# A change to a kernel

A Trainium2 kernel in Tile for eight cores. Each change is traced through the code before it is run; then its result is given, and at the end why.

## The inputs

From the reference program:

~~~python
kernel_name = 'mk_seq_preln_d1_jaxref_r8_388b5b'
_drawn_inputs = setup_float32
def setup_float32(seed: int=0):
    np.random.seed(seed)
    _w = jnp.asarray
    def _L0_attn_setup():
        import jax, jax.numpy as jnp
        import numpy as np
        B, T, D = (4, 512, 128)
        def _rmsnorm(y, w):
            return y * jax.lax.rsqrt(jnp.mean(y * y, axis=-1, keepdims=True) + 1e-06) * w
        key = jax.random.key(0)
        ks = jax.random.split(key, 6)
        std = np.sqrt(2.0 / D).astype(np.float32)
        return {'x': jax.random.normal(ks[0], (B, T, D), dtype=jnp.float32), 'Wr': jax.random.normal(ks[1], (D, D), dtype=jnp.float32) * std, 'Wk': jax.random.normal(ks[2], (D, D), dtype=jnp.float32) * std, 'Wv': jax.random.normal(ks[3], (D, D), dtype=jnp.float32) * std, 'Wo': jax.random.normal(ks[4], (D, D), dtype=jnp.float32) * std, 'decay': jnp.ones((D,), dtype=jnp.float32) * 0.99, 'ln_w': jnp.ones((D,), dtype=jnp.float32)}
    _L0_attn_in = _L0_attn_setup()
    def _L0_ffn_setup():
        import jax, jax.numpy as jnp
        import numpy as np
        NUM_EXPERTS = 8
        IN_FEATURES = 128
        HIDDEN_FEATURES = 512
        GATE_DIM = 16
        EPS = 0.0001
        key = jax.random.key(0)
        ks = jax.random.split(key, 7)
        hidden_states = jax.random.normal(ks[0], (1, 256, IN_FEATURES), dtype=jnp.float32)
        wg_red = jax.random.normal(ks[1], (GATE_DIM, IN_FEATURES), dtype=jnp.float32) * 0.02
        wg = jax.random.normal(ks[2], (NUM_EXPERTS, GATE_DIM), dtype=jnp.float32)
        w1 = jax.random.uniform(ks[3], (NUM_EXPERTS, IN_FEATURES, HIDDEN_FEATURES), dtype=jnp.float32)
        b1 = jax.random.uniform(ks[4], (NUM_EXPERTS, HIDDEN_FEATURES), dtype=jnp.float32)
        w2 = jax.random.uniform(ks[5], (NUM_EXPERTS, HIDDEN_FEATURES, IN_FEATURES), dtype=jnp.float32)
        b2 = jax.random.uniform(ks[6], (NUM_EXPERTS, IN_FEATURES), dtype=jnp.float32)
        return {'hidden_states': hidden_states, 'wg_red': wg_red, 'wg': wg, 'w1': w1, 'b1': b1, 'w2': w2, 'b2': b2}
    _L0_ffn_in = _L0_ffn_setup()
    _d = {'L0_attn_x': _L0_attn_in['x'], 'L0_attn_Wr': _L0_attn_in['Wr'], 'L0_attn_Wk': _L0_attn_in['Wk'], 'L0_attn_Wv': _L0_attn_in['Wv'], 'L0_attn_Wo': _L0_attn_in['Wo'], 'L0_attn_decay': _L0_attn_in['decay'], 'L0_attn_ln_w': _L0_attn_in['ln_w'], 'L0_ffn_wg_red': _L0_ffn_in['wg_red'], 'L0_ffn_wg': _L0_ffn_in['wg'], 'L0_ffn_w1': _L0_ffn_in['w1'], 'L0_ffn_b1': _L0_ffn_in['b1'], 'L0_ffn_w2': _L0_ffn_in['w2'], 'L0_ffn_b2': _L0_ffn_in['b2']}
    _x0 = _d['L0_attn_x']
    _d['L0_attn_x'] = jax.random.normal(jax.random.fold_in(jax.random.key(0), 1), (4, 1024, 128), dtype=_x0.dtype)
    del _x0
    return _d
def setup_float32(seed=0):
    import zlib
    import numpy as np
    out = dict(_drawn_inputs(seed))
    spreads = {'L0_attn_decay': (0.9900000095367432, 0.2), 'L0_attn_ln_w': (1.0, 0.6)}
    factors = {'L0_ffn_b1': 8.0, 'L0_ffn_b2': 8.0}
    for name, (base, spread) in spreads.items():
        noise = np.random.default_rng([zlib.crc32(name.encode()), seed]).standard_normal(out[name].shape)
        drawn = base * np.exp(spread * noise) if base else spread * noise
        out[name] = jnp.asarray(drawn.astype(out[name].dtype))
    for name, factor in factors.items():
        out[name] = (out[name] * factor).astype(out[name].dtype)
    return out
def setup_inputs():
    return {k: jnp.asarray(v).astype(jnp.bfloat16) for k, v in setup_float32(0).items()}
~~~

## The kernel

This version passes the check below.

~~~python
import numpy as np
from concourse.libnrt import PhysicalAddress, get_dma_mask_from_physical, logical_to_physical_core_id
from concourse import bass, mybir
F32 = mybir.dt.float32
F16 = mybir.dt.float16
BF16 = mybir.dt.bfloat16
I32 = mybir.dt.int32
ALU = mybir.AluOpType
ACT = mybir.ActivationFunctionType
AX = mybir.AxisListType
ENG = mybir.EngineType
def input_shard_spec():
    return {"L0_attn_x": (("core_a", "core_b"), "hbm", None)}
def kernel(tc, ins, outs):
    nc = tc.nc
    out = outs[0]
    V, S, T, G = nc.vector, nc.scalar, nc.tensor, nc.gpsimd
    LNEXP, EXPTANH, GELU = "natural_log_exp_and_others", "exp_and_others", "gelu_and_others"
    with tc.sbuf_pool(name="sb", bufs=1) as sb, tc.psum_pool(name="ps", bufs=1) as ps:
        def tile(shape, dt, name):
            return sb.tile(shape, dt, name=name)
        B = ps.tile([128, 8, 512], F32, name="B")
        BH = B[:].bitcast(BF16)
        x = tile([128, 4, 128], BF16, "x")
        W = {n: tile([128, 128], BF16, n) for n in ("Wk", "Wv", "Wr", "Wo")}
        dl = tile([128, 2], BF16, "dl")
        wgT = tile([16, 8], BF16, "wgT")
        wgr = tile([16, 128], BF16, "wgr")
        b1n = tile([128, 512], BF16, "b1n")
        b2s = tile([8, 128], BF16, "b2s")
        w1 = tile([128, 8, 512], BF16, "w1")
        w2 = tile([128, 8, 4, 128], BF16, "w2")
        def load_w1(es):
            nc.sync.dma_start(out=w1[:, es, :], in_=ins["L0_ffn_w1"][es, :, :].rearrange("e d h -> d e h"))
        def load_w2(es):
            nc.sync.dma_start(out=w2[:, es, :, :], in_=ins["L0_ffn_w2"][es, :, :].rearrange("e (p c) d -> p e c d", c=4))
        S.preload_act_table_set(LNEXP)
        nc.sync.dma_start(out=x[:], in_=ins["L0_attn_x"][:, :, :].flatten().rearrange("(p i d) -> p i d", p=128, i=4))
        nc.scalar.dma_start(out=dl[:, 0:1], in_=ins["L0_attn_decay"][:].rearrange("(p o) -> p o", o=1))
        nc.sync.dma_start(out=W["Wk"][:], in_=ins["L0_attn_Wk"][:, :])
        nc.scalar.dma_start(out=W["Wv"][:], in_=ins["L0_attn_Wv"][:, :])
        nc.scalar.dma_start(out=W["Wr"][:], in_=ins["L0_attn_Wr"][:, :])
        nc.sync.dma_start(out=wgT[:], in_=ins["L0_ffn_wg"][:, :].rearrange("e g -> g e"))
        nc.sync.dma_start(out=wgr[:], in_=ins["L0_ffn_wg_red"][:, :])
        nc.sync.dma_start(out=W["Wo"][:], in_=ins["L0_attn_Wo"][:, :])
        nc.sync.dma_start(out=dl[:, 1:2], in_=ins["L0_attn_ln_w"][:].rearrange("(p o) -> p o", o=1))
        load_w1(slice(0, 4))
        load_w1(slice(4, 8))
        load_w2(slice(0, 4))
        for g in range(4):
            nc.sync.dma_start(out=b1n[32 * g : 32 * g + 8, :], in_=ins["L0_ffn_b1"][:, :])
        nc.sync.dma_start(out=b2s[:], in_=ins["L0_ffn_b2"][:, :])
        spid = nc.sync.partition_id()
        allr = tile([128, 8, 512], BF16, "allr")
        every = tile([128, 8], F32, "every")
        cc_block = tc.collective(replica_groups=[list(range(8))], shared_outs=[every[:], allr[:]], sems=5)
        cc = cc_block.__enter__()
        sched = tc.manual_schedule(engines={ENG.Activation, ENG.DVE, ENG.PE, ENG.Pool})
        sched.__enter__()
        ident = tile([128, 128], BF16, "ident")
        V.memset(ident[:], 0.0)
        warm = tile([128, 512], BF16, "warm")
        V.memset(warm[:], 0.0)
        ones8 = tile([128, 128], BF16, "ones8")
        V.memset(ones8[:], 8.0)
        G.affine_select(out=ident[:], in_=ident[:], compare_op=ALU.not_equal, fill=1.0, base=0, pattern=[[-1, 128]], channel_multiplier=1)
        tcol = tile([128, 512], F32, "tcol")
        G.iota(tcol[:], pattern=[[1, 4], [4, 128]], base=0, channel_multiplier=0, allow_small_or_imprecise_dtypes=True)
        U8 = tile([128, 128], BF16, "U8")
        G.affine_select(out=U8[:], in_=ones8[:], compare_op=ALU.is_gt, fill=0.0, base=0, pattern=[[1, 128]], channel_multiplier=-1)
        prio = tile([128, 4, 8], F32, "prio")
        G.iota(prio[:], pattern=[[0, 4], [-1, 8]], base=8, channel_multiplier=0, allow_small_or_imprecise_dtypes=True)
        eC = tile([128, 4, 8], BF16, "eC")
        G.iota(eC[:], pattern=[[0, 4], [1, 8]], base=0, channel_multiplier=0, allow_small_or_imprecise_dtypes=True)
        io512 = tile([128, 512], F16, "io512")
        G.iota(io512[:], pattern=[[1, 8], [8, 64]], base=0, channel_multiplier=0, allow_small_or_imprecise_dtypes=True)
        iov = tile([128, 32], F16, "iov")
        G.iota(iov[:], pattern=[[8, 32]], base=0, channel_multiplier=0, allow_small_or_imprecise_dtypes=True)
        slot = tile([128, 4], F32, "slot")
        for q in range(2):
            G.iota(slot[64 * q : 64 * q + 64, :], pattern=[[2, 4]], base=q, channel_multiplier=8, allow_small_or_imprecise_dtypes=True)
        slotv = tile([128, 2], F32, "slotv")
        for q in range(4):
            G.iota(slotv[32 * q : 32 * q + 32, :], pattern=[[4, 2]], base=512 + q, channel_multiplier=8, allow_small_or_imprecise_dtypes=True)
        crall = tile([128, 72], F32, "crall")
        V.memset(crall[:], 0.0)
        V.memset(crall[:, 9:72:20], 1.0)
        V.memset(crall[:, 17:72:18], 512.0)
        crt = tile([128, 9], F32, "crt")
        pid = V.partition_id()
        V.tensor_copy(crt[:].unsqueeze(1), crall[:].rearrange("p (r f) -> p r f", r=8)[:, bass.ds(pid, 1), :])
        eps = tile([128, 3], F32, "eps")
        V.memset(eps[:, 0:1], 1e-5)
        V.memset(eps[:, 1:2], 4e-6)
        V.memset(eps[:, 2:3], 1.0)
        o16 = tile([16, 128], F32, "o16")
        V.memset(o16[:], 1.0)
        onec = tile([128, 1], BF16, "onec")
        V.memset(onec[:], 1.0 / 128.0)
        avg = tile([128, 128], F32, "avg")
        V.memset(avg[:], 1.0 / 128.0)
        g3 = tile([128, 25], BF16, "g3")
        V.memset(g3[:, 24:25], 1.0 / 128.0)
        ovmp = tile([128, 12], BF16, "ovmp")
        V.memset(ovmp[:], 0.0)
        def warm_up(n, cols=512, bank=7):
            for _ in range(n):
                T.matmul(B[:, bank, 0:cols], lhsT=warm[:, 0:128], rhs=warm[:, 0:cols], start=True, stop=True)
        def rsqrt(out_ap, in_ap, bias, nm, scale=1.0):
            t = tile(list(out_ap.shape), F32, "ln_" + nm)
            S.activation(t[:], in_ap, ACT.Ln, bias=bias, scale=scale)
            S.activation(out_ap, t[:], ACT.Exp, scale=-0.5)
        st1 = tile([128, 4, 6], F32, "st1")
        mv1 = tile([128, 4, 2], F32, "mv1")
        ld = tile([128, 4], F32, "ld")
        for i in range(2):
            V.bn_stats(st1[:, i, :], x[:, i, :])
        V.tensor_scalar(ld[:, 0:1], dl[:, 0:1], -1.0, 40.0, ALU.mult, ALU.min)
        for i in range(2, 4):
            V.bn_stats(st1[:, i, :], x[:, i, :])
        for i in range(4):
            V.bn_aggr(mv1[:, i, :], st1[:, i, :])
        S.activation(ld[:, 1:2], ld[:, 0:1], ACT.Exp)
        S.activation(ld[:, 2:3], ld[:, 1:2], ACT.Ln, bias=eps[:, 2:3])
        rstd1 = tile([128, 4], F32, "rstd1")
        rsqrt(rstd1[:], mv1[:, :, 1], eps[:, 0:1], "1")
        lgd = ld[:, 3:4]
        sc = tile([128, 2], F32, "sc")
        V.tensor_scalar(lgd, ld[:, 2:3], -1.0, float(np.log(np.float32(1e-7))), ALU.mult, ALU.max)
        wg2 = tile([16, 8], F32, "wg2")
        V.tensor_tensor(wg2[:], wgT[:], wgT[:], ALU.mult)
        V.tensor_scalar(sc[:, 1:2], lgd, crt[:, 8:9], float(np.log(1e10)), ALU.mult, ALU.add)
        xn_ps = [BH[:, bk, 0:256].rearrange("p (i f) -> p i f", i=2) for bk in (1, 6)]
        xr_ps = BH[:, 1, 512:1024].rearrange("p (i f) -> p i f", i=4)
        wT_ps = BH[:, 0, 0:512].rearrange("p (j f) -> p j f", j=4)
        warm_up(4)
        for i in range(4):
            T.transpose(xr_ps[:, i, :], x[:, i, :], ident[:])
        warm_up(1, 128)
        T.transpose(wT_ps[:, 0, :], W["Wk"][:], ident[:])
        warm_up(1)
        T.transpose(wT_ps[:, 1, :], W["Wv"][:], ident[:])
        warm_up(1)
        wT = tile([128, 3, 128], BF16, "wT")
        V.tensor_copy(wT[:, 0:2, :], wT_ps[:, 0:2, :])
        T.matmul(B[:, 5, 0:8], lhsT=o16[:], rhs=wg2[:], start=True, stop=True)
        T.transpose(wT_ps[:, 2, :], W["Wr"][:], ident[:])
        T.matmul(B[:, 5, 8:16], lhsT=wgr[:], rhs=wgT[:], start=True, stop=True)
        gi = tile([128, 8], F32, "gi")
        gi2 = tile([128, 8], F32, "gi2")
        xn = tile([128, 4, 128], BF16, "xn")
        xc = tile([128, 4, 128], F32, "xc")
        for hh in (1, 0):
            hs_ = slice(2 * hh, 2 * hh + 2)
            G.tensor_tensor(xc[:, hs_, :], x[:, hs_, :], mv1[:, hs_, 0:1].to_broadcast([128, 2, 128]), ALU.subtract)
            if hh == 1:
                G.tensor_tensor(xn[:, hs_, :], xc[:, hs_, :], rstd1[:, hs_].unsqueeze(2).to_broadcast([128, 2, 128]), ALU.mult)
        sel2 = tile([8, 8, 64], BF16, "sel2")
        sel2v = tile([8, 8, 32], BF16, "sel2v")
        G.tensor_copy(sel2[:], ident[0:8, 0:8].unsqueeze(2).to_broadcast([8, 8, 64]))
        G.tensor_copy(sel2v[:], ident[0:8, 0:8].unsqueeze(2).to_broadcast([8, 8, 32]))
        ones = tile([128, 128], BF16, "ones")
        G.memset(ones[:], 1.0)
        g10 = tile([128, 512], F32, "g10")
        S.activation(g10[:], tcol[:], ACT.Exp, bias=sc[:, 1:2], scale=lgd)
        S.activation(sc[:, 0:1], lgd, ACT.Exp)
        xnT = [tile([128, 256], BF16, f"xnT{hh}") for hh in range(2)]
        kg = tile([128, 512], F32, "kg")
        kv = tile([128, 128, 4], F32, "kv")
        g0 = tile([128, 8], F32, "g0")
        gc = tile([128, 8], F32, "gc")
        fh = [slice(256 * hh, 256 * hh + 256) for hh in range(2)]
        KB, VB = (2, 4), (3, 6)
        warm_up(1, 128)
        for hh in range(2):
            for i in (2 * hh, 2 * hh + 1):
                if hh == 0:
                    V.tensor_scalar(xn[:, i, :], x[:, i, :], mv1[:, i, 0:1], rstd1[:, i : i + 1], ALU.subtract, ALU.mult)
                T.transpose(xn_ps[hh][:, i % 2, :], xn[:, i, :], ident[:])
            if hh == 0:
                V.tensor_copy(wT[:, 2, :], wT_ps[:, 2, :])
            V.tensor_copy(xnT[hh][:], xn_ps[hh].rearrange("p i f -> p (i f)"))
            if hh == 0:
                V.tensor_scalar(gi[:], B[:, 5, 0:8], 1e-8, None, ALU.max)
                rsqrt(gi2[:], gi[:], 0.0, "gi")
                S.preload_act_table_set(EXPTANH)
        for hh in range(2):
            T.matmul(B[:, KB[hh], 0:256], lhsT=wT[:, 0, :], rhs=xnT[hh][:], start=True, stop=True)
            T.matmul(B[:, VB[hh], 0:256], lhsT=wT[:, 1, :], rhs=xnT[hh][:], start=True, stop=True)
        for hh in range(2):
            T.matmul(B[:, 7, fh[hh]], lhsT=wT[:, 2, :], rhs=xnT[hh][:], start=True, stop=True)
        for hh in range(2):
            V.scalar_tensor_tensor(kg[:, fh[hh]], g10[:, fh[hh]], 1.0, B[:, KB[hh], 0:256], ALU.min, ALU.mult)
            if hh == 0:
                V.tensor_tensor(g0[:], B[:, 5, 8:16], gi2[:], ALU.mult)
        T.matmul(B[:, 5, 16:24], lhsT=avg[:], rhs=g0[:], start=True, stop=True)
        T.transpose(wT_ps[:, 3, :], W["Wo"][:], ident[:])
        r_ps = B[:, 7, :]
        warm_up(4, bank=2)
        for hh in range(2):
            V.tensor_tensor(
                kv[:].rearrange("d p i -> d i p")[:, 2 * hh : 2 * hh + 2, :], kg[:, fh[hh]].rearrange("d (i p) -> d i p", i=2),
                B[:, VB[hh], 0:256].rearrange("d (i p) -> d i p", i=2), ALU.mult,
            )
            if hh == 0:
                V.tensor_tensor(gc[:], g0[:], B[:, 5, 16:24], ALU.subtract)
        gr = tile([128, 2, 8], F32, "gr")
        G.tensor_copy(g3[:, 0:8], gc[:])
        G.tensor_tensor(gr[:, 0, :], gc[:], g3[:, 0:8], ALU.subtract)
        G.tensor_copy(g3[:, 8:16], gr[:, 0, :])
        G.tensor_tensor(gr[:, 1, :], gr[:, 0, :], g3[:, 8:16], ALU.subtract)
        G.tensor_copy(g3[:, 16:24], gr[:, 1, :])
        G.tensor_scalar(eC[:], eC[:], 1.0 / 1024.0, None, ALU.mult)
        lnw = tile([128, 1], F32, "lnw")
        G.tensor_copy(lnw[:], dl[:, 1:2])
        st = tile([128, 128, 4], F32, "st")
        V.tensor_tensor_scan(
            st[:].rearrange("d p i -> d (p i)"), sc[:, 0:1].to_broadcast([128, 512]),
            kv[:].rearrange("d p i -> d (p i)"), 0.0, ALU.mult, ALU.add,
        )
        mine = tile([128, 1], F32, "mine")
        V.tensor_copy(mine[:], st[:, 127, 3:4])
        V.memset(w2[0:1, 4, 0, 0:1], 0.0)
        th = tile([128, 512], F32, "th")
        S.activation(th[:], r_ps, ACT.Tanh, scale=0.5)
        Edec = tile([128, 512], F32, "Edec")
        S.activation(Edec[:], tcol[:], ACT.Exp, bias=lgd, scale=lgd)
        xrT = tile([128, 4, 128], BF16, "xrT")
        S.copy(xrT[:], xr_ps)
        rE = tile([128, 512], F32, "rE")
        V.scalar_tensor_tensor(rE[:], th[:], 1.0, Edec[:], ALU.add, ALU.mult)
        inc = cc.remote_dma_broadcast_einops(every[:].unsqueeze(2), mine[:], remote_sem=cc.sems[0], repeat="R p f -> S p R f")
        cc.wait_inc(cc.sems[0], inc, acquire=[every[:]])
        load_w2(slice(4, 8))
        T.matmul(B[:, 5, 32:57], lhsT=W["Wo"][:], rhs=g3[:], start=True, stop=True)
        for i in range(4):
            for q in range(3):
                T.matmul(B[:, 5, 64 + 8 * i : 72 + 8 * i], lhsT=xrT[:, i, :], rhs=g3[:, 8 * q : 8 * q + 8], start=q == 0, stop=q == 2)
        warm_up(6, bank=2)
        for g in range(4):
            T.matmul(B[:, 4, 128 * g : 128 * g + 128], lhsT=sel2[:, 2 * g : 2 * g + 2, :].rearrange("k q s -> k (q s)"), rhs=b2s[:], start=True, stop=True)
        for g in range(2):
            T.matmul(B[:, 1, 128 * g : 128 * g + 128], lhsT=sel2v[:, 4 * g : 4 * g + 4, :].rearrange("k q s -> k (q s)"), rhs=b2s[:], start=True, stop=True)
        y1 = tile([128, 512], F32, "y1")
        V.scalar_tensor_tensor(
            y1[:].rearrange("d (i p) -> d i p", i=4), th[:].rearrange("d (i p) -> d i p", i=4), 1.0,
            st[:].rearrange("d p i -> d i p"), ALU.add, ALU.mult,
        )
        hs = tile([128, 25], F32, "hs")
        S.copy(hs[:], B[:, 5, 32:57])
        xg = tile([128, 4, 8], F32, "xg")
        S.copy(xg[:].rearrange("p i e -> p (i e)"), B[:, 5, 64:96])
        S.preload_act_table_set(LNEXP)
        rhsO = tile([128, 146], BF16, "rhsO")
        h9 = tile([128, 2, 9], F32, "h9")
        G.tensor_tensor(h9[:, 0, 0:8], hs[:, 0:8], hs[:, 8:16], ALU.add)
        G.tensor_copy(h9[:, 0, 8:9], hs[:, 24:25])
        G.tensor_tensor(h9[:, 0, 0:8], h9[:, 0, 0:8], hs[:, 16:24], ALU.add)
        G.tensor_tensor(h9[:, 1, :], h9[:, 0, :], lnw[:].to_broadcast([128, 9]), ALU.mult)
        G.tensor_copy(rhsO[:, 128:137], h9[:, 1, :])
        G.tensor_tensor(rhsO[:, 137:146], h9[:, 1, :], rhsO[:, 128:137], ALU.subtract)
        junk = tile([128, 8], F32, "junk")
        carry = tile([128, 1], F32, "carry")
        V.tensor_tensor(junk[:], every[:], crt[:, 0:8], ALU.mult)
        V.tensor_reduce(carry[:], junk[:], AX.X, ALU.add)
        V.tensor_scalar(rhsO[:, 0:128], wT_ps[:, 3, :], hs[:, 24:25], lnw[:], ALU.subtract, ALU.mult)
        y = tile([128, 4, 128], BF16, "y")
        for hh in range(2):
            V.scalar_tensor_tensor(y[:, 2 * hh : 2 * hh + 2, :].rearrange("d i p -> d (i p)"), rE[:, 256 * hh : 256 * hh + 256], carry[:], y1[:, 256 * hh : 256 * hh + 256], ALU.mult, ALU.add)
        b2bc = tile([128, 4, 128], F32, "b2bc")
        b2v = tile([128, 2, 128], F32, "b2v")
        V.tensor_copy(b2bc[:].rearrange("p g d -> p (g d)"), B[:, 4, :])
        V.tensor_copy(b2v[:].rearrange("p g d -> p (g d)"), B[:, 1, 0:256])
        ysq = tile([128, 4, 128], BF16, "ysq")
        ms_ps = B[:, 6, 0:4]
        for hh in range(2):
            S.activation(ysq[:, 2 * hh : 2 * hh + 2, :], y[:, 2 * hh : 2 * hh + 2, :], ACT.Square)
        for i in range(4):
            T.matmul(ms_ps[:, i : i + 1], lhsT=ysq[:, i, :], rhs=onec[:], start=True, stop=True)
        ov = B[:, 2:4, 0:274].rearrange("p b (i n) -> p b i n", i=2)
        for i in range(4):
            o_i = ov[:, i // 2, i % 2, :]
            T.matmul(o_i[:, 128:137], lhsT=y[:, i, :], rhs=rhsO[:, 128:137], start=True, stop=False)
            T.matmul(o_i[:, 128:137], lhsT=y[:, i, :], rhs=rhsO[:, 137:146], start=False, stop=True)
            T.matmul(o_i[:, 0:128], lhsT=y[:, i, :], rhs=rhsO[:, 0:128], start=True, stop=True)
        rs = tile([128, 4], F32, "rs")
        rsqrt(rs[:], ms_ps, eps[:, 1:2], "rms")
        HB = ((0, 1, 4, 5), (2, 3, 7, 6))
        def b1c(g, c):
            return b1n[32 * g : 32 * g + 8, :].rearrange("e (p c) -> e c p", c=4)[:, c, :]
        def bias1(h):
            for c in range(4):
                for g in range(4):
                    T.matmul(
                        B[:, HB[h][g], :].rearrange("p (e c s) -> p e c s", e=2, c=4)[:, :, c, :], lhsT=b1c(g, c),
                        rhs=ident[32 * g : 32 * g + 8, 34 * g : 34 * g + 2].unsqueeze(2).to_broadcast([8, 2, 64]), start=c == 0, stop=False,
                        tile_position=(32 * g, 0),
                    )
        rsb = rs[:].rearrange("p (b i) -> p b i", b=2).unsqueeze(3)
        lg9 = tile([128, 4, 9], F32, "lg9")
        V.tensor_tensor(lg9[:].rearrange("p (b i) e -> p b i e", b=2), ov[:, :, :, 128:137], rsb.to_broadcast([128, 2, 2, 9]), ALU.mult)
        x2c = tile([128, 4, 128], F32, "x2c")
        def x2c_(i):
            V.scalar_tensor_tensor(x2c[:, i, :], ov[:, i // 2, i % 2, 0:128], rs[:, i : i + 1], xc[:, i, :], ALU.mult, ALU.add)
        lg = tile([128, 4, 8], F32, "lg")
        V.tensor_tensor(lg[:], lg9[:, :, 0:8], xg[:], ALU.add)
        x2c_(0)
        mx = tile([128, 4], F32, "mx")
        V.tensor_reduce(mx[:], lg[:], AX.X, ALU.max)
        mxb = mx[:].unsqueeze(2).to_broadcast([128, 4, 8])
        x2c_(1)
        oh0 = tile([128, 4, 8], F32, "oh0")
        V.tensor_tensor(oh0[:], lg[:], mxb, ALU.is_equal)
        x2c_(2)
        oh1 = tile([128, 4, 8], F32, "oh1")
        V.tensor_tensor(oh1[:], oh0[:], prio[:], ALU.mult)
        x2c_(3)
        pm = tile([128, 4], F32, "pm")
        V.tensor_reduce(pm[:], oh1[:], AX.X, ALU.max)
        oh = tile([128, 4, 8], BF16, "oh")
        V.tensor_tensor(oh[:], oh1[:], pm[:].unsqueeze(2).to_broadcast([128, 4, 8]), ALU.is_equal)
        warm_up(6)
        rk_ps = B[:, 6, 64:96].rearrange("p (i e) -> p i e", i=4)
        T.matmul(rk_ps, lhsT=ones8[:], rhs=eC[:], start=True, stop=False)
        T.matmul(rk_ps, lhsT=U8[:], rhs=oh[:], start=False, stop=False)
        T.matmul(
            rk_ps.rearrange("p (h j) e -> p h j e", h=2)[:, :, 1, :], lhsT=ones8[:],
            rhs=oh[:].rearrange("p (h j) e -> p h j e", h=2)[:, :, 0, :], start=False, stop=True,
        )
        bias1(0)
        pe = tile([128, 4, 8], F32, "pe")
        V.tensor_tensor(pe[:], rk_ps, oh[:], ALU.mult)
        pos = tile([128, 4], F32, "pos")
        V.tensor_reduce(pos[:], pe[:], AX.X, ALU.add)
        ss2 = tile([128, 4], F32, "ss2")
        sq2 = tile([128, 128], BF16, "sq2")
        rstd2 = tile([128, 4], F32, "rstd2")
        r2b = rstd2[:].unsqueeze(2)
        xn2 = tile([128, 4, 128], BF16, "xn2")
        for i in range(4):
            S.activation(sq2[:], x2c[:, i, :], ACT.Square, accum_out=ss2[:, i : i + 1])
        rsqrt(rstd2[:], ss2[:], eps[:, 0:1], "2", scale=1.0 / 128.0)
        lm = tile([128, 4, 8], F32, "lm")
        G.tensor_tensor(lm[:], lg[:], mxb, ALU.subtract)
        m2 = tile([128, 4], F32, "m2")
        G.tensor_tensor(m2[:], lg9[:, :, 8], mv1[:, :, 0], ALU.add)
        om = tile([128, 6, 4], F32, "om")
        G.tensor_scalar(om[:, 2, :], pm[:], -1.0, 520.0, ALU.mult, ALU.add)
        G.tensor_tensor(lm[:], lm[:], r2b.to_broadcast([128, 4, 8]), ALU.mult)
        G.tensor_tensor(xn2[:, 2:4, :], x2c[:, 2:4, :], r2b[:, 2:4, :].to_broadcast([128, 2, 128]), ALU.mult)
        S.mul(xn2[:, 0, :], x2c[:, 0, :], rstd2[:, 0:1])
        S.mul(xn2[:, 1, :], x2c[:, 1, :], rstd2[:, 1:2])
        ex = tile([128, 4, 8], F32, "ex")
        S.activation(ex[:], lm[:], ACT.Exp)
        S.preload_act_table_set(GELU)
        ovmf = tile([128, 4], F32, "ovmf")
        P = tile([128, 4, 512], BF16, "P")
        for i in range(2):
            V.tensor_scalar(P[:, i, :], io512[:], pos[:, i : i + 1], None, ALU.is_equal)
        V.tensor_scalar(ovmp[:, 4:8], pos[:], 512.0, None, ALU.is_ge)
        for i in range(2, 4):
            V.tensor_scalar(P[:, i, :], io512[:], pos[:, i : i + 1], None, ALU.is_equal)
        xsT = tile([128, 2, 512], BF16, "xsT")
        xsv = tile([128, 32], BF16, "xsv")
        XB = (7, 6)
        warm_up(2, bank=2)
        def gather(h):
            for j in range(2):
                T.matmul(B[:, XB[h], :], lhsT=xn2[:, 2 * h + j, :], rhs=P[:, 2 * h + j, :], start=j == 0, stop=j == 1)
        gather(0)
        ovr_ps = B[:, 3, 480:485]
        T.matmul(ovr_ps, lhsT=U8[:], rhs=ovmp[:, 4:9], start=True, stop=False)
        for k in range(1, 5):
            T.matmul(ovr_ps, lhsT=ones8[:], rhs=ovmp[:, 4 - k : 9 - k], start=False, stop=k == 4)
        for q in range(2):
            V.tensor_copy(xsT[:, 0, 256 * q : 256 * q + 256], B[:, 7, 256 * q : 256 * q + 256])
        ovr = tile([128, 5], F32, "ovr")
        V.tensor_copy(ovr[:], ovr_ps)
        ovf = tile([128, 1], I32, "ovf")
        V.tensor_scalar(ovf[:], ovr[:, 4:5], 256.0, None, ALU.is_gt)
        gather(1)
        G.tensor_scalar(ovmf[:], pos[:], 512.0, None, ALU.is_ge)
        G.tensor_scalar(om[:, 0, :], ovmf[:], -4096.0, 4096.0, ALU.mult, ALU.add)
        G.tensor_tensor(om[:, 2, :], om[:, 2, :], pos[:], ALU.subtract)
        G.tensor_tensor(om[:, 1, :], om[:, 0, :], ovr[:, 0:4], ALU.add)
        G.tensor_tensor(om[:, 3, :], om[:, 2, :], ovr[:, 0:4], ALU.add)
        G.tensor_tensor(om[:, 4, :], om[:, 3, :], ovmf[:], ALU.mult)
        G.tensor_tensor(om[:, 5, :], om[:, 4, :], pos[:], ALU.add)
        dg = tile([128, 4, 128], F16, "dg")
        G.tensor_tensor(dg[:], ident[:].unsqueeze(1).to_broadcast([128, 4, 128]), om[:, 5, :].unsqueeze(2).to_broadcast([128, 4, 128]), ALU.mult)
        x2 = tile([128, 4, 128], F32, "x2")
        G.tensor_tensor(x2[:], x2c[:], m2[:].unsqueeze(2).to_broadcast([128, 4, 128]), ALU.add)
        sume = tile([128, 4], F32, "sume")
        score = tile([128, 4], F32, "score")
        V.tensor_reduce(sume[:], ex[:], AX.X, ALU.add)
        V.reciprocal(score[:], sume[:])
        fin = tile([128, 4, 128], BF16, "fin")
        hT = [[tile([128, 2, 4, 64], BF16, f"hT{h}{g}") for g in range(4)] for h in range(2)]
        osb = tile([128, 2, 4, 128], BF16, "osb")
        osv = tile([128, 2, 128], BF16, "osv")
        PT = tile([128, 4, 512], BF16, "PT")
        PTv = tile([128, 2, 512], BF16, "PTv")
        hV = [tile([128, 4, 4, 32], BF16, f"hV{g}") for g in range(2)]
        pr = tile([128, 512], F16, "pr")
        def w1c(e, c):
            return w1[:, e, :].rearrange("d (p c) -> d c p", c=4)[:, c, :]
        def up(h, g):
            hp = B[:, HB[h][g], :].rearrange("p (e c s) -> p e c s", e=2, c=4)
            for q in range(2):
                e = 2 * g + q
                for c in range(4):
                    T.matmul(hp[:, q, c, :], lhsT=w1c(e, c), rhs=xsT[:, h, 64 * e : 64 * e + 64], start=False, stop=q == 1 and c == 3)
            S.activation(hT[h][g][:], hp, ACT.Gelu)
        OB = ((4, 5), (2, 3))
        def down(h, k):
            for j in range(2):
                g = 2 * k + j
                cs = slice(128 * j, 128 * j + 128)
                for c in range(4):
                    for q in range(2):
                        T.matmul(B[64 * q : 64 * q + 64, OB[h][k], cs], lhsT=hT[h][g][:, q, c, :], rhs=w2[:, 2 * g + q, c, :], start=j == 0 and c == 0, stop=j == 1 and c == 3)
            V.tensor_tensor(
                osb[:, h, 2 * k : 2 * k + 2, :].rearrange("p g d -> p (g d)"), B[:, OB[h][k], 0:256],
                b2bc[:, 2 * k : 2 * k + 2, :].rearrange("p g d -> p (g d)"), ALU.add,
            )
        def back(h, b):
            for g in range(4):
                for j in range(2):
                    i = 2 * h + j
                    T.matmul(B[:, b, 128 * j : 128 * j + 128], lhsT=PT[:, g, 128 * i : 128 * i + 128], rhs=osb[:, h, g, :], start=g == 0 and j == 0, stop=False)
            for g in range(2):
                for j in range(2):
                    i = 2 * h + j
                    T.matmul(B[:, b, 128 * j : 128 * j + 128], lhsT=PTv[:, g, 128 * i : 128 * i + 128], rhs=osv[:, g, :], start=False, stop=g == 1 and j == 1)
            for j in range(2):
                i = 2 * h + j
                u = B[:, b, 128 * j : 128 * j + 128]
                V.scalar_tensor_tensor(fin[:, i, :], u, score[:, i : i + 1], x2[:, i, :], ALU.mult, ALU.add)
        for g in range(4):
            up(0, g)
        V.tensor_copy(xsT[:, 1, :], B[:, 6, :])
        flag = nc.values_load(ovf[0:1, 0:1], engines=[ENG.PE, ENG.DVE, ENG.Activation, ENG.Pool, ENG.SP])
        with tc.If(flag != 0, preferred_fallthrough_block=False):
            for i in range(4):
                T.transpose(BH[:, 5, 128 * i : 128 * i + 128], xn2[:, i, :], ident[:])
            xn2T = tile([128, 512], BF16, "xn2T")
            V.tensor_copy(xn2T[:], BH[:, 5, 0:512])
            wt = tile([128, 4, 8], F32, "wt")
            V.tensor_tensor(wt[:], oh[:], score[:].unsqueeze(2).to_broadcast([128, 4, 8]), ALU.mult)
            V.memset(score[:], 0.0)
            hD = tile([128, 4, 512], BF16, "hD")
            w1e = tile([128, 512], BF16, "w1e")
            w2e = tile([128, 4, 128], BF16, "w2e")
            ohe = tile([8, 512], BF16, "ohe")
            wte = tile([128, 4], F32, "wte")
            with tc.For_i(0, 8) as e:
                V.tensor_copy(w1e[:].unsqueeze(1), w1[:, bass.ds(e, 1), :])
                V.tensor_copy(ohe[:], ident[0:8, bass.ds(e, 1)].to_broadcast([8, 512]))
                V.tensor_copy(w2e[:].unsqueeze(1), w2[:, bass.ds(e, 1), :, :])
                V.tensor_copy(wte[:].unsqueeze(2), wt[:, :, bass.ds(e, 1)])
                for c in range(4):
                    h_p = B[:, c % 2, :]
                    T.matmul(h_p, lhsT=b1c(0, c), rhs=ohe[:], start=True, stop=False)
                    T.matmul(h_p, lhsT=w1e[:].rearrange("d (p c) -> d c p", c=4)[:, c, :], rhs=xn2T[:], start=False, stop=True)
                    S.activation(hD[:, c, :], h_p, ACT.Gelu)
                oe = B[:, 4, :].rearrange("p (i d) -> p i d", i=4)
                for i in range(4):
                    T.matmul(oe[:, i, :], lhsT=ohe[:, 0:128], rhs=b2s[:], start=True, stop=False)
                    for c in range(4):
                        T.matmul(oe[:, i, :], lhsT=hD[:, c, i * 128 : (i + 1) * 128], rhs=w2e[:, c, :], start=False, stop=c == 3)
                for i in range(4):
                    V.scalar_tensor_tensor(x2[:, i, :], oe[:, i, :], wte[:, i : i + 1], x2[:, i, :], ALU.mult, ALU.add)
        bias1(1)
        up(1, 0)
        up(1, 1)
        Pv = tile([128, 4, 32], BF16, "Pv")
        V.tensor_tensor(Pv[:], iov[:].unsqueeze(1).to_broadcast([128, 4, 32]), om[:, 1, :].unsqueeze(2).to_broadcast([128, 4, 32]), ALU.is_equal)
        for i in range(4):
            T.matmul(B[:, 0, 0:32], lhsT=xn2[:, i, :], rhs=Pv[:, i, :], start=i == 0, stop=i == 3)
        V.tensor_copy(xsv[:], B[:, 0, 0:32])
        up(1, 2)
        up(1, 3)
        for i in range(4):
            T.matmul(B[:, 5, 128 * i : 128 * i + 128], lhsT=ones[:], rhs=dg[:, i, :], start=True, stop=True)
        V.tensor_copy(pr[:], B[:, 5, :])
        for c in range(4):
            for g in range(2):
                T.matmul(
                    B[:, g, :].rearrange("p (e c s) -> p e c s", e=4, c=4)[:, :, c, :], lhsT=b1c(g, c),
                    rhs=ident[32 * g : 32 * g + 8, 36 * g : 36 * g + 4].unsqueeze(2).to_broadcast([8, 4, 32]), start=c == 0, stop=False,
                    tile_position=(32 * g, 0),
                )
        for g in range(2):
            hp = B[:, g, :].rearrange("p (e c s) -> p e c s", e=4, c=4)
            for q in range(4):
                for c in range(4):
                    T.matmul(hp[:, q, c, :], lhsT=w1c(4 * g + q, c), rhs=xsv[:], start=False, stop=q == 3 and c == 3)
            S.activation(hV[g][:], hp, ACT.Gelu)
        for g in range(4):
            V.tensor_scalar(PT[:, g, :], pr[:], slot[:, g : g + 1], None, ALU.is_equal)
        down(0, 0)
        down(0, 1)
        for g in range(2):
            V.tensor_scalar(PTv[:, g, :], pr[:], slotv[:, g : g + 1], None, ALU.is_equal)
        down(1, 0)
        for g in range(2):
            cs = slice(128 * g, 128 * g + 128)
            for c in range(4):
                for q in range(4):
                    T.matmul(B[32 * q : 32 * q + 32, 7, cs], lhsT=hV[g][:, q, c, :], rhs=w2[:, 4 * g + q, c, :], start=g == 0 and c == 0, stop=g == 1 and c == 3, tile_position=(0, 32 * q))
        V.tensor_tensor(osv[:].rearrange("p g d -> p (g d)"), B[:, 7, 0:256], b2v[:].rearrange("p g d -> p (g d)"), ALU.add)
        back(0, 6)
        down(1, 1)
        back(1, 4)
        sched.__exit__(None, None, None)
        fs = [slice(256 * h, 256 * h + 256) for h in range(2)]
        for arm in tc.SwitchCoreId([ENG.Pool], n=256):
            rank = arm.logical % 8
            phys = [logical_to_physical_core_id(arm.logical - rank + r, arm.node_id_4) for r in range(8)]
            masks = [get_dma_mask_from_physical(p, phys[0]) for p in phys]
            root = PhysicalAddress.from_phys(phys[0])
            for h in range(2):
                cc.remote_dma(
                    allr[:, rank, fs[h]], fin[:, 2 * h : 2 * h + 2, :].rearrange("p i d -> p (i d)"), remote_sem=cc.sems[1 + 2 * h + rank // 4],
                    pid=root.pnc, routing_id=root.rid, dma_engine_mask=masks[rank],
                )
            if rank == 0:
                for h in range(2):
                    for q in range(2):
                        rs_ = slice(4 * q, 4 * q + 4)
                        cc.wait_inc(cc.sems[1 + 2 * h + q], sum(bin(m).count("1") for m in masks[rs_]), acquire=[allr[:, rs_, fs[h]]])
        with tc.If(spid == 0):
            for h in range(2):
                for q in range(2):
                    rs_ = slice(4 * q, 4 * q + 4)
                    nc.sync.dma_start(out=out[:, :, :].flatten().rearrange("(r p f) -> p r f", r=8, p=128)[:, rs_, fs[h]], in_=allr[:, rs_, fs[h]])
        cc_block.__exit__(None, None, None)
~~~

## The check

Each version is built for the chip and then run in the instruction-level simulator with its race detector on. The run must end, and the outputs must be finite and agree with the reference within bounds. A version can fail by a data race, a semaphore race, a deadlock, NaN or inf, wrong values, a read of memory that it has not written, or a refusal by the build. The simulator fills memory that was never written with NaN and refuses most reads of bytes that still belong to an earlier tile. Tile gives a tile its slot at its first write; tiles of one tag take their slots in the order in which the code first writes them, while other ready work may be reordered; a deadlock over slots is found when the kernel is built. The race detector takes semaphore waits and drains, with what follows from them, as order. Queue order serves between TensorE's matmuls and transposes, except in the row-tile case below; on another engine it does not order a compute instruction's write after an earlier compute instruction's read, whatever the distance. It also counts as data races, when nothing orders them, two engines on one PSUM bank and 32-partition quadrant, reads included; two matmuls from different row tiles of one tiling mode into one bank and quadrant; and two Pool instructions in which different Q7 cores both read or both write the same 16 partitions, the cores being counted from each operand's start partition. A wait on an engine's compute instruction covers its earlier compute instructions. Most reads of SBUF or PSUM bytes last written under another tensor's name are refused, padding included.

## Change 1, to the kernel above

~~~diff
--- before.py
+++ after.py
@@ -289,13 +289,15 @@
         def b1c(g, c):
             return b1n[32 * g : 32 * g + 8, :].rearrange("e (p c) -> e c p", c=4)[:, c, :]
         def bias1(h):
-            for c in range(4):
-                for g in range(4):
-                    T.matmul(
-                        B[:, HB[h][g], :].rearrange("p (e c s) -> p e c s", e=2, c=4)[:, :, c, :], lhsT=b1c(g, c),
-                        rhs=ident[32 * g : 32 * g + 8, 34 * g : 34 * g + 2].unsqueeze(2).to_broadcast([8, 2, 64]), start=c == 0, stop=False,
-                        tile_position=(32 * g, 0),
-                    )
+            for k in range(2):
+                for c in range(4):
+                    for j in range(2):
+                        g, rg = 2 * k + j, 2 * j + c % 2
+                        T.matmul(
+                            B[:, HB[h][g], :].rearrange("p (e c s) -> p e c s", e=2, c=4)[:, :, c, :], lhsT=b1c(rg, c),
+                            rhs=ident[32 * rg : 32 * rg + 8, 32 * rg + 2 * g : 32 * rg + 2 * g + 2].unsqueeze(2).to_broadcast([8, 2, 64]),
+                            start=c == 0, stop=False, tile_position=(32 * rg, 0),
+                        )
         rsb = rs[:].rearrange("p (b i) -> p b i", b=2).unsqueeze(3)
         lg9 = tile([128, 4, 9], F32, "lg9")
         V.tensor_tensor(lg9[:].rearrange("p (b i) e -> p b i e", b=2), ov[:, :, :, 128:137], rsb.to_broadcast([128, 2, 2, 9]), ALU.mult)
@@ -355,10 +357,8 @@
         S.preload_act_table_set(GELU)
         ovmf = tile([128, 4], F32, "ovmf")
         P = tile([128, 4, 512], BF16, "P")
+        V.tensor_scalar(ovmp[:, 4:8], pos[:], 512.0, None, ALU.is_ge)
         for i in range(2):
-            V.tensor_scalar(P[:, i, :], io512[:], pos[:, i : i + 1], None, ALU.is_equal)
-        V.tensor_scalar(ovmp[:, 4:8], pos[:], 512.0, None, ALU.is_ge)
-        for i in range(2, 4):
             V.tensor_scalar(P[:, i, :], io512[:], pos[:, i : i + 1], None, ALU.is_equal)
         xsT = tile([128, 2, 512], BF16, "xsT")
         xsv = tile([128, 32], BF16, "xsv")
@@ -367,18 +367,21 @@
         def gather(h):
             for j in range(2):
                 T.matmul(B[:, XB[h], :], lhsT=xn2[:, 2 * h + j, :], rhs=P[:, 2 * h + j, :], start=j == 0, stop=j == 1)
-        gather(0)
         ovr_ps = B[:, 3, 480:485]
         T.matmul(ovr_ps, lhsT=U8[:], rhs=ovmp[:, 4:9], start=True, stop=False)
         for k in range(1, 5):
             T.matmul(ovr_ps, lhsT=ones8[:], rhs=ovmp[:, 4 - k : 9 - k], start=False, stop=k == 4)
-        for q in range(2):
-            V.tensor_copy(xsT[:, 0, 256 * q : 256 * q + 256], B[:, 7, 256 * q : 256 * q + 256])
+        gather(0)
         ovr = tile([128, 5], F32, "ovr")
         V.tensor_copy(ovr[:], ovr_ps)
         ovf = tile([128, 1], I32, "ovf")
         V.tensor_scalar(ovf[:], ovr[:, 4:5], 256.0, None, ALU.is_gt)
+        for i in range(2, 4):
+            V.tensor_scalar(P[:, i, :], io512[:], pos[:, i : i + 1], None, ALU.is_equal)
         gather(1)
+        for q in range(2):
+            V.tensor_copy(xsT[:, 0, 256 * q : 256 * q + 256], B[:, 7, 256 * q : 256 * q + 256])
+        V.tensor_copy(xsT[:, 1, :], B[:, 6, :])
         G.tensor_scalar(ovmf[:], pos[:], 512.0, None, ALU.is_ge)
         G.tensor_scalar(om[:, 0, :], ovmf[:], -4096.0, 4096.0, ALU.mult, ALU.add)
         G.tensor_tensor(om[:, 2, :], om[:, 2, :], pos[:], ALU.subtract)
@@ -436,15 +439,12 @@
                 i = 2 * h + j
                 u = B[:, b, 128 * j : 128 * j + 128]
                 V.scalar_tensor_tensor(fin[:, i, :], u, score[:, i : i + 1], x2[:, i, :], ALU.mult, ALU.add)
-        for g in range(4):
-            up(0, g)
-        V.tensor_copy(xsT[:, 1, :], B[:, 6, :])
         flag = nc.values_load(ovf[0:1, 0:1], engines=[ENG.PE, ENG.DVE, ENG.Activation, ENG.Pool, ENG.SP])
         with tc.If(flag != 0, preferred_fallthrough_block=False):
             for i in range(4):
-                T.transpose(BH[:, 5, 128 * i : 128 * i + 128], xn2[:, i, :], ident[:])
+                T.transpose(BH[:, 7, 128 * i : 128 * i + 128], xn2[:, i, :], ident[:])
             xn2T = tile([128, 512], BF16, "xn2T")
-            V.tensor_copy(xn2T[:], BH[:, 5, 0:512])
+            V.tensor_copy(xn2T[:], BH[:, 7, 0:512])
             wt = tile([128, 4, 8], F32, "wt")
             V.tensor_tensor(wt[:], oh[:], score[:].unsqueeze(2).to_broadcast([128, 4, 8]), ALU.mult)
             V.memset(score[:], 0.0)
@@ -459,17 +459,19 @@
                 V.tensor_copy(w2e[:].unsqueeze(1), w2[:, bass.ds(e, 1), :, :])
                 V.tensor_copy(wte[:].unsqueeze(2), wt[:, :, bass.ds(e, 1)])
                 for c in range(4):
-                    h_p = B[:, c % 2, :]
+                    h_p = B[:, 2 + c % 2, :]
                     T.matmul(h_p, lhsT=b1c(0, c), rhs=ohe[:], start=True, stop=False)
                     T.matmul(h_p, lhsT=w1e[:].rearrange("d (p c) -> d c p", c=4)[:, c, :], rhs=xn2T[:], start=False, stop=True)
                     S.activation(hD[:, c, :], h_p, ACT.Gelu)
-                oe = B[:, 4, :].rearrange("p (i d) -> p i d", i=4)
+                oe = B[:, 6, :].rearrange("p (i d) -> p i d", i=4)
                 for i in range(4):
                     T.matmul(oe[:, i, :], lhsT=ohe[:, 0:128], rhs=b2s[:], start=True, stop=False)
                     for c in range(4):
                         T.matmul(oe[:, i, :], lhsT=hD[:, c, i * 128 : (i + 1) * 128], rhs=w2e[:, c, :], start=False, stop=c == 3)
                 for i in range(4):
                     V.scalar_tensor_tensor(x2[:, i, :], oe[:, i, :], wte[:, i : i + 1], x2[:, i, :], ALU.mult, ALU.add)
+        for g in range(4):
+            up(0, g)
         bias1(1)
         up(1, 0)
         up(1, 1)
~~~

### Trace

1. The diff, hunk by hunk.
 - `bias1`: the loop becomes k, c, j. Bank `HB[h][g]` is now fed from row group `rg = 2 * j + c % 2` instead of `g`. The touched operands are `b1n`, `ident`, and banks 0, 1, 4, 5 (h=0) and 2, 3, 7, 6 (h=1).
 - `ovmp[:, 4:8]` is written before `P`, and `P[:, 2:4]` moves to a later place.
 - `gather(0)` goes behind the `ovr_ps` matmuls. The `xsT` copies from banks 7 and 6 go behind `gather(1)`.
 - `up(0, g)` leaves its place before the `If`.
 - Inside the `If`: the transposes go to bank 7, `h_p` to banks 2 and 3, and `oe` to bank 6.
 - `up(0, g)` reappears after the `If`.

2. Operands of the new `bias1`. `b1c(rg, c)` reads `b1n[32*rg : 32*rg+8]`. The loop `for g in range(4)` of DMAs puts the same eight rows of `L0_ffn_b1` at 0, 32, 64 and 96, so any rg gives the same bias. The rhs is `ident[32*rg : 32*rg+8, 32*rg+2*g : 32*rg+2*g+2]`. Row e of it is 1 where e = 2g+q, which selects expert 2g+q. For rg=3, g=3 the columns are 102..103, inside 128. The start partitions 0, 32, 64, 96 agree with `tile_position=(32 * rg, 0)`. The values would be the old ones.

3. Accumulation flags in `bias1`. For one bank, c=0 has `start=True`, and c=1, 2, 3 have `start=False` on other columns of that bank. The Trainium skill's PSUM page says the first clears the bank's bits and the later ones overwrite where a bit is clear. If the matmuls ran one after another, the sums would be right.

4. The row tiles by bank, h=0, in issue order:
 - k=0, c=0: j=0 gives g=0, rg=0, bank 0; j=1 gives g=1, rg=2, bank 1.
 - k=0, c=1: j=0 gives g=0, rg=1, bank 0; j=1 gives g=1, rg=3, bank 1.
 - k=0, c=2: bank 0 from rg=0, bank 1 from rg=2.
 - k=0, c=3: bank 0 from rg=1, bank 1 from rg=3.
 - k=1, c=0 to c=3: bank 4 from rg 0, 1, 0, 1 and bank 5 from rg 2, 3, 2, 3.

 Each bank therefore receives matmuls from two row tiles. In the old code bank `HB[h][g]` was fed only from row tile g.

5. Does anything order the bank 0 write from row tile 0 (c=0) before the one from row tile 32 (c=1)? Both outputs cover all 128 partitions, so all four quadrants are shared. Both operands span 8 rows with a `tile_position` in 32-row strips, so the tiling mode is the same. The Trainium skill's PSUM page states that different row tiles may not access one PSUM bank at the same time, that the ISA does not restrict it, and that such writes raise the collision error or give wrong sums. The check gives queue order between TensorE instructions no force across row tiles of one tiling mode in one bank and quadrant.

6. Could a wait stand between them? Between the two lies one matmul, c=0, j=1, into bank 1. Its possible waits are on earlier users of bank 1, such as the `b2v` copy by V, or on its loads. The bank 1 reader precedes `bias1` in the code and does not depend on the bank 0 matmul. The c=1 operands `b1n` and `ident` were written long before, by DMA and by V and Pool. No instruction of another engine consumes the c=0 result before c=1 issues: `up(0, 0)` with its Gelu is the first reader of bank 0. Tile gives two TensorE instructions queue order only. So no completion of c=0 is awaited. The pair stays unordered, and the same holds for c=1 against c=2 and c=2 against c=3.

7. Do the different columns (c strides of the bank) help? No: the rule is by bank and quadrant, and the columns do not matter to it.

8. The `P` and `ovmp` order. PE runs ovr, `gather(0)`, `gather(1)`. V runs ovmp, P0, P1, ovr copy, ovf, P2, P3, then the xsT copies. The ovr copy needs only the `ovr_ps` matmuls, which need ovmp; `gather(1)` needs P2 and P3; the xsT copies need the gathers. There is no cycle. `ovmp` columns 0..3 and 8..11 keep the zeros of `V.memset(ovmp[:], 0.0)`, so the `ovmp[:, 4 - k : 9 - k]` reads are written.

9. The `xsT` reads come after `gather(1)` in the code, so bank 6 holds gathered data. `rk_ps` in bank 6 was read by `pe` before `gather(1)` clears the bank. This closes.

10. The `If` arm. Banks 0, 1, 4, 5 now hold the open bias groups of `bias1(0)` across the arm, because `up(0, g)` comes later. The arm writes 7, 2, 3 and 6, which are disjoint from those. Bank 7 and bank 6 were copied into `xsT` before the arm; bank 3's `ovr_ps` was copied into `ovr`; bank 2 held `ov`, already consumed by `x2c_`, and warm-up data. `start=True` in those banks cannot clear the bits of 0, 1, 4, 5. This closes on bank numbers.

11. `up(0, g)` after the arm reads `xsT[:, 0]` and adds to banks 0, 1, 4, 5, with its Gelus filling `hT[0][g]` ahead of `down(0, 0)`, the first reader. `bias1(1)` writes 2, 3, 7, 6 afterwards, whose last readers are the `xsT` copies and the arm. `bias1(1)` repeats the row tile pattern of step 4 in banks 2, 3, 7 and 6.

12. Weighing. The moved gathers, the bank renaming and the late `up` hold. The fault is the alternation `c % 2` in `rg`: one bank, four shared quadrants, two row tiles, no wait between. It lies on the straight path, does not depend on schedule or on `flag`, and is met first in `bias1(0)`. Since values would agree under serial execution, the forecast is a PSUM conflict reported as a data race, not wrong values.

Verdict before the run: it fails with a data race (chance of passing: 4 in 100).

### Result

The version failed with a data race.

~~~text
concourse.bass_interp.WorkerRaceCondition: Worker process crashed during simulation: 1 (exit code 1), 2 (exit code 1), 3 (exit code 1), 4 (exit code 1), 5 (exit code 1), 6 (exit code 1), 7 (exit code 1), 8 (exit code 1)
Worker 1 raised bass_rust.PsumBankConflict: PSUM bank conflict (core 0): PE WRITE(B_100) and the earlier PE WRITE(B_100) both use PSUM bank 0, partitions 0-31, and nothing orders them: the earlier instruction is PE instruction #166 and engine PE is only synchronized with PE instructions through #146. PSUM collision: two Tensor Engine matmuls from different row tiles (stationary operands at SBUF partitions 0 and 32, tiling mode 32x128) write the same PSUM bank quadrant (partitions 0-127 and 0-127) without ordering. The PE array runs different row tiles of one tiling mode concurrently; on trn2 t [cut]
Prior Instruction I-415 :  PE Matmult out=[dt.float32@B_100_set:[[4096, 128], [256, 2], [1, 64]]] in=[dt.bfloat16@ident_140_set:[[128, 8], [1, 2], [0, 64]], dt.bfloat16@b1n_109_set:[[512, 8], [4, 128]]] start_tensor_calc=True stop_tensor_calc=False tile_size=(32, 128) tile_position=(0, 0) ldweights=False  layer=timed_kernel
Current Instruction I-417 :  PE Matmult out=[dt.float32@B_100_set+64:[[4096, 128], [256, 2], [1, 64]]] in=[dt.bfloat16@ident_140_set+4128:[[128, 8], [1, 2], [0, 64]], dt.bfloat16@b1n_109_set+16385:[[512, 8], [4, 128]]] start_tensor_calc=False stop_tensor_calc=False tile_size=(32, 128) tile_position=(32, 0) ldweights=False  layer=timed_kernel
Prior Instruction Traceback:
File "kernel.py", line 332, in kernel
bias1(0)
File "kernel.py", line 296, in bias1
T.matmul(
~~~

## Trying a fix

Steps 4 to 6 found this fault. I-415 (c=0, `tile_position=(0, 0)`) and I-417 (c=1, `(32, 0)`) write bank 0; the latter is bank 0's second matmul, and PE is synchronized only through #146, before #166. A repair must give each bank one row tile.

~~~diff
--- before.py
+++ after.py
@@ -293,5 +293,5 @@
                 for c in range(4):
                     for j in range(2):
-                        g, rg = 2 * k + j, 2 * j + c % 2
+                        g, rg = 2 * k + j, 2 * j + k
                         T.matmul(
                             B[:, HB[h][g], :].rearrange("p (e c s) -> p e c s", e=2, c=4)[:, :, c, :], lhsT=b1c(rg, c),
~~~

Row groups 0, 2, 1, 3 now feed banks 0, 1, 4, 5, and likewise 2, 3, 7, 6, each for all four c, while alternate matmuls still change row tile. Earlier eight-row writes into banks 1, 4 and, in the arm, 3 and 6 are read by V or Activation before the bias, which waits for those reads. The remaining risk is a second fault in the bias groups held open across the arm, or in the moved gathers. Chance of passing: 87 in 100.

The patched version passed the check.

The run confirms that one row tile per bank, in both `bias1` calls, passes; the patched version was not run on a chip. It is a cure and adds no wait. One row tile per bank was not the only possible repair, as "must" says above: a completed wait between the writes of two row tiles would also satisfy the rule. It gives up only the change of row group by `c % 2` inside a bank; the k, c, j order stays. I-417 is bank 0's second bias matmul: `wT_ps` transposes wrote that bank earlier. The pass does not prove the other hunks singly.

## Why change 1 failed

The deciding rule is in the check's text and on the Trainium skill's PSUM page: different row tiles of one tiling mode may not write one bank and quadrant together, and queue order does not help. Before the change, `lhsT=b1c(g, c)` with `tile_position=(32 * g, 0)` kept one row tile per bank. A chip is at risk too: that page reports a measured collision, with error 1004 at four or more fp32 columns per matmul. This kernel on a chip: not run.

The trace in hindsight. The forecast of a data race was right, and steps 4 to 6 decided it. The message bears out step 6's finding that no wait stands between the two writes.

Step 11's list of last readers is incomplete: when the arm is skipped, bank 2 is last read by `x2c_` and bank 3 by the `ovr` copy, and nothing turns on it.

The doubts closed in steps 8 to 11 about the moved gathers and the late `up(0, g)` are supported by the patched version, which keeps those hunks and changes the choice of `rg` alone. Whether its run took the `If` arm is not printed, so it may not have tested the arm's renamed banks. Step 11's repeat of the faulty pattern in `bias1(1)` was not reached, because the check of the failing version stopped in `bias1(0)`.

To carry over. When a change redistributes row-tiled matmuls over row groups, list for each PSUM bank and quadrant which row tiles of one tiling mode write it, and require either a single one there or a completed wait or an explicit drain between the writes of different ones, even where the columns differ.
